# GNN kernel: first-hop phase limited to the tiles that hold edges, with matching semaphore counts, and the dynamic list loop reordered

A Trainium2 kernel in raw Bass, reviewed for correctness before it was run.

## The reference

~~~python
import numpy as np
import jax
import jax.numpy as jnp
def _softmax(x, axis=-1):
    return jax.nn.softmax(x, axis=axis)
def _gelu(x):
    return jax.nn.gelu(x, approximate=True)
def _silu(x):
    return jax.nn.silu(x)
def _sigmoid(x):
    return jax.nn.sigmoid(x)
def _layernorm(x, axis=-1, eps=1e-05):
    m = jnp.mean(x, axis=axis, keepdims=True)
    v = jnp.var(x, axis=axis, keepdims=True)
    return (x - m) / jnp.sqrt(v + eps)
def _scatter_add(tgt, idx, src, axis=0):
    return tgt.at[idx].add(src)
def _segment_sum(src, seg, n):
    return jax.ops.segment_sum(src, seg, n)
kernel_name = 'mk_gnn_resnorm_d1_gnn_r64_b60282'
def setup_inputs(seed: int=0):
    np.random.seed(seed)
    _w = jnp.asarray
    def _rec_inputs():
        import jax
        import jax.numpy as jnp
        _gk = jax.random.key(seed)
        x = -0.0002117 + 1 * jax.random.normal(jax.random.fold_in(_gk, 1), (100000, 256), jnp.float32)
        src = jax.random.randint(jax.random.fold_in(_gk, 2), (25000,), 0, 100000, jnp.int32)
        dst = jax.random.randint(jax.random.fold_in(_gk, 3), (25000,), 0, 100000, jnp.int32)
        _o = jnp.argsort(dst, stable=True)
        src = src[_o]
        dst = dst[_o]
        edge_weight = jax.random.uniform(jax.random.fold_in(_gk, 12), (25000,), jnp.float32, 0.0, 0.03125)
        return (x, src, dst, edge_weight)
    x, src, dst, edge_weight = _rec_inputs()
    def _L0_gnn_setup():
        import jax, jax.numpy as jnp
        import numpy as np
        N_NODES = 100000
        N_EDGES = 50000
        D_IN = 256
        N_BLOCKS = 4
        D_OUT = 256
        def _spmm(edge_src, edge_dst, edge_weight, feats, n_nodes):
            msgs = edge_weight[:, None] * feats[edge_src]
            return jax.ops.segment_sum(msgs, edge_dst, num_segments=n_nodes)
        key = jax.random.key(seed)
        ks = jax.random.split(key, 6)
        x = jax.random.normal(ks[0], (N_NODES, D_IN), dtype=jnp.float32)
        edge_src = jax.random.randint(ks[1], (N_EDGES,), 0, N_NODES, dtype=jnp.int32)
        edge_dst = jax.random.randint(ks[2], (N_EDGES,), 0, N_NODES, dtype=jnp.int32)
        edge_weight = jax.random.uniform(ks[3], (N_EDGES,), dtype=jnp.float32) / 32.0
        stdv_w = 1.0 / np.sqrt(D_OUT)
        shared_weight = jax.random.uniform(ks[4], (D_IN * N_BLOCKS, D_OUT), minval=-stdv_w, maxval=stdv_w, dtype=jnp.float32)
        stdv_b = 1.0 / np.sqrt(D_OUT)
        output_bias = jax.random.uniform(ks[5], (D_OUT,), minval=-stdv_b, maxval=stdv_b, dtype=jnp.float32)
        return {'x': x, 'edge_src': edge_src, 'edge_dst': edge_dst, 'edge_weight': edge_weight, 'shared_weight': shared_weight, 'output_bias': output_bias}
    _L0_gnn_all = _L0_gnn_setup()
    _L0_gnn_in = {k: v for k, v in _L0_gnn_all.items() if k in ('shared_weight', 'output_bias')}
    del _L0_gnn_all
    return {'x': x, 'src': src, 'dst': dst, 'edge_weight': edge_weight, 'L0_gnn_shared_weight': _L0_gnn_in['shared_weight'], 'L0_gnn_output_bias': _L0_gnn_in['output_bias']}
def reference(x, src, dst, edge_weight, L0_gnn_shared_weight, L0_gnn_output_bias):
    import jax
    import jax.numpy as jnp
    def _L0_gnn_ref(x, edge_src, edge_dst, edge_weight, shared_weight, output_bias):
        import jax, jax.numpy as jnp
        import numpy as np
        N_NODES = 100000
        N_EDGES = 50000
        D_IN = 256
        N_BLOCKS = 4
        D_OUT = 256
        def _spmm(edge_src, edge_dst, edge_weight, feats, n_nodes):
            msgs = edge_weight[:, None] * feats[edge_src]
            return jax.ops.segment_sum(msgs, edge_dst, num_segments=n_nodes)
        n_nodes, d_in = x.shape
        n_blocks = shared_weight.shape[0] // d_in
        feats = [x]
        cur = x
        for _ in range(n_blocks - 1):
            cur = _spmm(edge_src, edge_dst, edge_weight, cur, n_nodes)
            feats.append(cur)
        concat = jnp.concatenate(feats, axis=1)
        return concat @ shared_weight + output_bias
    x = _layernorm(x + _L0_gnn_ref(x, src, dst, edge_weight, L0_gnn_shared_weight, L0_gnn_output_bias), axis=-1)
    return x
_drawn_inputs = setup_inputs
def setup_inputs(seed=0):
    import zlib
    import numpy as np
    out = dict(_drawn_inputs(seed))
    spreads = {}
    factors = {'edge_weight': 25.137}
    for name, (base, spread) in spreads.items():
        noise = np.random.default_rng([zlib.crc32(name.encode()), seed]).standard_normal(out[name].shape)
        drawn = base * np.exp(spread * noise) if base else spread * noise
        out[name] = jnp.asarray(drawn.astype(out[name].dtype))
    for name, factor in factors.items():
        out[name] = (out[name] * factor).astype(out[name].dtype)
    return out
~~~

## The kernel before

This version passed the check below.

Parts that the change does not touch are left out, as marked.

~~~python
def gnn_program(nc, x, src, dst, edge_weight, weight, bias, out):
    import concourse.bass as bass
    from concourse import mybir
    from contextlib import ExitStack
    f32, i32, bf16 = mybir.dt.float32, mybir.dt.int32, mybir.dt.bfloat16
    ALU = mybir.AluOpType
    ACT = mybir.ActivationFunctionType
    N, D = x.shape
    E = src.shape[0]
    P = 128
    KC = D // P
    BLOCKS = weight.shape[0] // D
    EPS = 1e-5
    RPP = 4
    UROWS = P * RPP
    UNITS = N // UROWS
    TAIL_ROWS = N - UNITS * UROWS
    TAIL_RPP = 2
    TAIL_P = TAIL_ROWS // TAIL_RPP
    assert TAIL_P * TAIL_RPP == TAIL_ROWS and TAIL_P % 16 == 0
    STEP = 3
    RING = 2 * STEP
    PAIR, FOUR = 2, 4
    PAIRS = 2 * UNITS + 1
    EPT = P - 1
    G = 4
    Q = 2 * G
    FULL = E // EPT
    REST = E - FULL * EPT
    REAL = FULL + 1
    TILES = REAL + -REAL % Q
    SLOTS = 2 * P
    assert 0 < REST < EPT and P < FULL < SLOTS - 1 and TILES <= SLOTS - Q
    KEYED = FULL + 1
    ABSENT = 1 << 23
    CROWS = TILES * P
    FIELDS = 9
    A_UNIT = STEP
    A_STEPS = TILES // Q
    LIST_UNIT = A_UNIT + PAIR * A_STEPS
    LIST0 = 4
    LIST_STEPS = 5
    LIST_ALL = LIST0 + LIST_STEPS + 1
    B_UNIT = LIST_UNIT + PAIR * LIST_ALL + STEP
    B_STEPS = LIST_STEPS
    BRIDGE_UNIT = B_UNIT + FOUR * B_STEPS
    FIRST_GROUPS = 2 * LIST_STEPS
    C_UNIT = BRIDGE_UNIT + STEP
    D_UNIT = C_UNIT + PAIR * FIRST_GROUPS + FOUR
    D_STEPS = REAL // Q
    GROUPS_MIN = FIRST_GROUPS + 1
    GROUPS_MAX = TILES // G
    LATE0 = Q * D_STEPS
    assert D_UNIT + STEP * D_STEPS == UNITS
    ZERO_FILLS = TILES // G
    AHEAD0 = REAL - Q
    AHEAD_PARTS = ((AHEAD0, LATE0 - AHEAD0), (LATE0, 2), (LATE0 + 2, REAL - LATE0 - 2))
    A_FILLS = A_STEPS
    u_dram = nc.dram_tensor("u_rows", (CROWS + SLOTS * P, D), f32).ap()
    c1_dram = nc.dram_tensor("c1_rows", (CROWS, D), f32).ap()
    c2_dram = nc.dram_tensor("c2_rows", (CROWS, D), f32).ap()
    c2_list_dram = nc.dram_tensor("c2_list_rows", (CROWS, D), f32).ap()
    list_dram = nc.dram_tensor("listed_edges", (P * TILES, FIELDS), f32).ap()
    keys_out_dram = nc.dram_tensor("keys_out", (SLOTS * P,), f32).ap()
    keys_out2_dram = nc.dram_tensor("keys_out2", (SLOTS * P,), f32).ap()
    ahead_dram = nc.dram_tensor("ahead_rows", (Q * P, D), f32).ap()
    tail_keys_dram = nc.dram_tensor("tail_keys", (SLOTS, P), f32).ap()
    ctx = ExitStack()
    with ctx:
        def sb(name, shape, dt=f32):
            return ctx.enter_context(nc.sbuf_tensor(name, shape, dt))
        def pb(name):
            return ctx.enter_context(nc.psum_tensor(name, [P, 2 * D], f32))
        def sem(name):
            return ctx.enter_context(nc.semaphore(name))
# ... lines 76 to 208 left out
        LAST_PAIR = 2 * D_UNIT
# ... lines 210 to 320 left out
        late_shift = sem("late_shift")
        late_normed = sem("late_normed")
        late_out = sem("late_out")
        all_out = sem("all_out")
        ctx.enter_context(nc.allow_non_contiguous_dma(reason="a few hundred single keys"))
        block = ctx.enter_context(nc.Block())
        def until(eng, s, value):
            if not isinstance(value, int) or value > 0:
                eng.wait_ge(s, value)
        def group_count(eng):
            eng.wait_ge(groups_ready, 1)
            return eng.value_load(more_groups[0:1, 0:1], min_val=0, max_val=GROUPS_MAX - GROUPS_MIN) + GROUPS_MIN
        def late_count(eng):
# ... lines 334 to 366 left out
        def list_count(m, groups):
            return 16 * G * groups + (16 * G * A_STEPS if m >= 2 else 0)
        def tile_rows(table, t, n):
            return table[bass.ds(t * P, n * P), :].rearrange("(k p) d -> p k d", p=P)
        @block.sync
        def _(sp):
# ... lines 373 to 397 left out
            def zero_c2(k):
                sp.dma_start(c2_dram[bass.ds(k * UROWS, UROWS), :].rearrange("(p r) d -> p (r d)", r=RPP),
                             zeros[:, :]).then_inc(rows_ready, 16)
            def load_keys(a, half, place):
                until(sp, sel_ready, Q * a + G * half - 2 * G + 1)
                sp.dma_start(half_keys[(2 * place + half) % 3], keys_out_dram[bass.ds(a * (Q * P) + half * (G * P), G * P)].partition_broadcast(P)).then_inc(keys_loaded[half], 16)
            def store_c1(a, half):
                sp.wait_ge(sum_copied, Q * a + G * half + G)
                sp.dma_start(tile_rows(c1_dram, Q * a + G * half, G), sums[:, G * half:G * half + G, :]).then_inc(halves_stored[half], 16)
            def store_u(a, half):
                sp.wait_ge(u_copied, Q * a + G * half + G)
                sp.dma_start(tile_rows(u_dram, Q * a + G * half, G), u_out[:, G * half:G * half + G, :]).then_inc(u_stored[half], 16)
            def tile_keys(first, n):
                return bass.AP(dst.tensor, dst.offset + first, [[EPT, n], [1, P]])
            sp.dma_start(x_ring[0][:, :], unit_rows(x, 0)).then_inc(x_loaded[0], 16)
            sp.wait_ge(blank, 1)
            sp.dma_start(dst_i[1:P, 0, :], tile_keys(EPT - 1, P - 1)).then_inc(edges_loaded, 16)
            sp.dma_start(dst_i[0:FULL - P, 1, :], tile_keys(P * EPT - 1, FULL - P)).then_inc(edges_loaded, 16)
# ... lines 416 to 438 left out
            zeroed = A_FILLS
            def step_a(a, dense, place):
                more = not isinstance(a, int) or a < A_STEPS - 1
                store_behind(dense, 0)
# ... lines 443 to 468 left out
            for l in range(1, LIST_ALL):
                if l == 2:
                    for k in range(Q):
                        q = (AHEAD0 + k) % Q
                        sp.wait_ge(tailx_in[q], 16)
                        sp.dma_start(ahead_dram[k * P:(k + 1) * P, :], rows_in[q][:, :]).then_inc(rows_ready, 16)
                if l == LIST0 - 1:
                    sp.wait_ge(listed_copied, A_STEPS)
# ... lines 477 to 521 left out
            C_TILE = TILES + G * n_groups
# ... lines 523 to 597 left out
        def _(pool):
# ... lines 599 to 605 left out
            pool.iota(place_number[:, :], [[1, P]], base=0, channel_multiplier=0,
                      allow_small_or_imprecise_dtypes=True).then_inc(numbers_ready, 1)
            pool.iota(row_r[:, :, :], [[P * P, 2], [1, P]], base=0, channel_multiplier=P,
                      allow_small_or_imprecise_dtypes=True).then_inc(numbers_ready, 1)
            pool.iota(group_starts[:, :], [[G * EPT, GROUPS_MAX]], base=0, channel_multiplier=0,
                      allow_small_or_imprecise_dtypes=True).then_inc(numbers_ready, 1)
            pool.iota(position[:, :], [[EPT, SLOTS]], base=-1, channel_multiplier=1,
                      allow_small_or_imprecise_dtypes=True).then_inc(numbers_ready, 1)
            pool.iota(stored_limit[:, 0:LATE0], [[STEP * UROWS, D_STEPS], [0, Q]], base=UROWS * D_UNIT, channel_multiplier=0,
                      allow_small_or_imprecise_dtypes=True)
            pool.memset(stored_limit[:, LATE0:SLOTS], float(N)).then_inc(numbers_ready, 1)
            pool.iota(tile_rank[:, :], [[-1, LATE0]], base=LATE0, channel_multiplier=0,
                      allow_small_or_imprecise_dtypes=True).then_inc(numbers_ready, 1)
            pool.iota(spare_row[:, :], [[P, SLOTS]], base=CROWS, channel_multiplier=1,
                      allow_small_or_imprecise_dtypes=True).then_inc(numbers_ready, 1)
            pool.wait_ge(consts, 4)
            pool.affine_select(out=below[:, :], in_=below[:, :], compare_op=ALU.is_gt, fill=0.0,
# ... lines 623 to 630 left out
            def gather(dest, table, index, s):
                pool.indirect_dma_start(dest, None, table, bass.IndirectOffsetOnAxis(ap=index, axis=0),
                                        bounds_check=bound, oob_is_err=False).then_inc(s, 16)
            def scatter(table, source, index, s):
                pool.indirect_dma_start(table, bass.IndirectOffsetOnAxis(ap=index, axis=0), source, None,
                                        bounds_check=bound, oob_is_err=False).then_inc(s, 16)
            def gather_a(a, q, k):
                if q == 0:
                    pool.wait_ge(gather_staged, a + 1)
                    limit(N)
                if not isinstance(a, int) or a > 0:
                    pool.wait_ge(summed, Q * a - Q + q + 1)
                limit(N)
                gather(rows_in[q][:, :], x[:, :], gather_idx[k][:, q:q + 1], gathered[q])
            def look_up(a, q, k):
# ... lines 646 to 650 left out
                gather(tails_found[:, q, :], tail_keys_dram, table_idx[k][:, q:q + 1], table_done[q // G])
            def step_a(a, dense, place):
                last = isinstance(a, int) and a == A_STEPS - 1
                if isinstance(a, int) and a == 1:
# ... lines 655 to 665 left out
            for q in range(Q):
                look_up(A_STEPS - 1, q, (A_STEPS - 1) % 3)
            pool.wait_ge(tables_ready, 2)
            limit(N)
            pool.wait_ge(summed, TILES)
            limit(N)
            for k in range(Q):
                q = (AHEAD0 + k) % Q
                gather(rows_in[q][:, :], x[:, :], ahead_idx[:, k:k + 1], tailx_in[q])
            def list_group(g, k):
                pool.wait_ge(list_staged, g + 1)
                limit(P * TILES)
                for q in range(G):
# ... lines 679 to 686 left out
            def gather_b(q, k, staged, sums_before, from_dram):
                if staged is not None:
                    pool.wait_ge(gather_staged, staged)
                    limit(CROWS)
                pool.wait_ge(summed, sums_before)
                limit(CROWS)
                gather(rows_in[q][:, :], from_dram, gather_idx[k][:, q:q + 1], gathered[q])
            def scatter_c2(q, k, staged, copied):
                if staged is not None:
                    pool.wait_ge(scatter_staged, staged)
                    limit(CROWS)
                pool.wait_ge(sum_copied, copied)
                limit(CROWS)
                scatter(c2_dram[:, :], sums[:, q, :], scatter_idx[k][:, q:q + 1], c2_scattered[q // 2])
            for half in range(2):
                pool.wait_ge(halves_stored[half], 16 * A_STEPS)
                limit(CROWS)
            pool.wait_ge(rows_ready, 16 * (ZERO_FILLS + Q))
# ... lines 705 to 718 left out
            C_TILE = TILES + G * n_groups
            C_STAGED = A_STEPS + B_STEPS + 1 + G * (n_groups - FIRST_GROUPS)
            for q in range(G):
                pool.wait_ge(c2_scattered[q], 32 * B_STEPS + (32 * (n_groups - FIRST_GROUPS) if q < 2 else 0))
                limit(CROWS)
            for half in range(2):
                pool.wait_ge(u_stored[half], 16 * A_STEPS)
                limit(CROWS)
            def gather_c(n, k):
                pool.wait_ge(gather_staged, C_STAGED + n + 1)
                limit(CROWS)
                pool.wait_ge(summed, C_TILE + n - G + 1)
                limit(CROWS)
                gather(rows_in[k][:, :], c2_dram, gather_idx[0][:, k:k + 1], gathered[k])
# ... lines 733 to 752 left out
            LAG = 3 * G
# ... lines 754 to 816 left out
        def _(act):
            PAIR_AT = {FOUR: {q: q for q in range(Q)}, STEP: {0: 0, 1: 1, 2: 2, 4: 3, 5: 4, 6: 5},
                       PAIR: {0: 0, 2: 1, 4: 2, 6: 3}, 1: {0: 0, 4: 1}}
            LAST_PAIRS_AT = {1: 1, 2: 2, 3: 3, 5: 4, 6: 5, 7: 6}
            ROOTS_AT = {FOUR: {1: -1, 3: 0, 5: 1, 7: 2}, STEP: {2: -1, 4: 0, 7: 1}, PAIR: {2: -1, 6: 0}, 1: {4: -1}}
            ROWS_AT = {FOUR: {0: (-3, 1), 1: (-2, 0), 2: (-2, 1), 3: (-1, 0), 4: (-1, 1), 5: (0, 0), 6: (0, 1), 7: (1, 0)},
# ... lines 823 to 825 left out
            def copy_xT(p, rows=P):
# ... lines 827 to 829 left out
                view = [t[:, :].rearrange("p (q c) -> p q c", c=P)[:, :, 0:rows] for t in (columns, turned_bank(p)[0])]
                act.copy(view[0], view[1]).then_inc(xT_copied, 1)
            def roots(u, k, rows=P, tiles=RPP):
                act.wait_ge(var_ready, u + 1)
                act.activation(std[k][0:rows, 0:tiles], mean_var[k][0:rows, 0:tiles, 1], ACT.Sqrt,
# ... lines 835 to 870 left out
                    dense_slot(dense, q)
            def count_tiles(a, q):
                last = act.activation(sign_out[q][:, 0:KEYED], first_keys[:, :], ACT.Sign, scale=-1.0,
                                      bias=source_key[:, bass.ds(Q * a + q, 1)], accum_out=signs[:, bass.ds(Q * a + q, 1)])
                if q == Q - 1:
                    last.then_inc(signs_ready, 1)
            def carry_into(e, row, last_row, gathers, first=False):
                act.wait_ge(gathered[row], gathers)
                if first:
                    act.copy(rows_in[row][0:1, :], zeros[0:1, 0:D]).then_inc(carry_ready, 1)
                else:
                    act.wait_ge(summed, e)
                    act.copy(rows_in[row][0:1, :], last_row).then_inc(carry_ready, 1)
            def copy_sum(e, bank, k, stores=None, scatters=None):
                act.wait_ge(summed, e + 1)
                if stores is not None:
                    until(act, halves_stored[k // G], stores)
                if scatters is not None and k % 2 == 0:
                    until(act, c2_scattered[k // 2], scatters)
                act.copy(sums[:, k, :], ps_sum[bank][:, 0:D]).then_inc(sum_copied, 1)
            def copy_sums(j, k, stores):
                act.wait_ge(summed, 2 * j + 2)
                if k % G == 0:
                    until(act, halves_stored[k // G], stores)
                act.copy(sums[:, k:k + 2, :].rearrange("p k d -> p (k d)"), ps_sum[j % 2][:, :]).then_inc(sum_copied, 2)
            def copy_c1T(j):
                act.wait_ge(c1_turned, j + 1)
                until(act, u_psum, 2 * j - 2)
                act.copy(cT[j % 2][:, :], ps_u[0][:, :]).then_inc(c1T_copied, 1)
            act.dma_start(w_sb[:, 0:KC, :], weight[0:D, :].rearrange("(c p) n -> p c n", p=P)).then_inc(w0_loaded, 16)
            for k in range(2):
                act.dma_start(bias2[:, k * D:(k + 1) * D], bias.partition_broadcast(P)).then_inc(bias_loaded, 16)
            act.wait_ge(blank, 3)
            for table, ap in ((src_i, src), (w_l, edge_weight)):
                whole = ap[0:FULL * EPT].rearrange("(t c) -> t c", c=EPT)
# ... lines 906 to 914 left out
            for q in range(1, Q):
                dense_slot(first_step, q)
            act.wait_ge(first_keys_ready, 1)
            def step_a(a, dense, place):
                for q in range(Q):
                    e = Q * a + q
                    carry_into(e, q, ps_sum[(e - 1) // 2 % 2][0:1, (q + 1) % 2 * D:((q + 1) % 2 + 1) * D], 16 * a + 16, e == 0)
                    if q % 2 == 0 and e > 0:
                        copy_sums(e // 2 - 1, (q - 2) % Q, 16 * (a if q > 0 else a - 1))
                    if q % 2 == 1 and e > 2:
                        copy_c1T(e // 2 - 1)
                    dense_slot(dense, q)
                    count_tiles(a, q)
            each_a_step(step_a)
            for l in range(LIST_ALL):
                for q in range(Q):
                    if l == 0 and q == 0:
                        copy_sums(TILES // 2 - 1, Q - 2, None)
                    if l == 0 and q == 1:
                        copy_c1T(TILES // 2 - 1)
                    dense_slot(list_step(l), q)
            dense_step(bridge_b)
            for b in range(B_STEPS):
                for q in range(Q):
                    e = TILES + Q * b + q
                    carry_into(e, q, ps_sum[(q + 1) % 2][0:1, 0:D], 16 * (A_STEPS + b + 1), b == 0 and q == 0)
# ... lines 941 to 955 left out
            C_TILE = TILES + G * n_groups
            dense_step(bridge_c)
            for half in range(2):
                act.wait_ge(halves_stored[half], 16 * (A_STEPS + B_STEPS) + (16 * (n_groups - FIRST_GROUPS) if half == 0 else 0))
            for q in range(G):
                act.wait_ge(c2_scattered[q], 32 * B_STEPS + (32 * (n_groups - FIRST_GROUPS) if q < 2 else 0))
            def carry_c(g, k, first=False):
                carry_into(C_TILE + G * g + k, k, ps_sum[(k + 1) % 2][0:1, 0:D], 16 * (A_STEPS + B_STEPS + 2) + 16 * (n_groups - FIRST_GROUPS) + 16 * g, first)
            def copy_sum_c(n, k):
                until(act, t_psum, n - G + 1)
                copy_sum(C_TILE + n, k % 2, k)
            def copy_t(n, k):
                act.wait_ge(t_psum, n + 1)
                until(act, v_psum, n - 1)
                act.copy(tT[k % 2], ps_t[:, :]).then_inc(t_copied, 1)
            carry_c(0, 0, True)
            for n in range(G * FIRST_GROUPS):
# ... lines 973 to 990 left out
            def copy_ta(n, q):
                act.wait_ge(ta_psum, n + 1)
                until(act, cy_psum, n - 3)
                act.copy(cT_last[q % G][:, :], ps_tail[q % G][:, 0:D]).then_inc(ta_copied, 1)
            def c_roots(g, half):
                act.wait_ge(cvar_ready, g + 1)
# ... lines 997 to 1048 left out
        def _(pe):
# ... lines 1050 to 1089 left out
            def turn_lists(lists, done):
# ... lines 1091 to 1094 left out
                last.then_inc(done, 1)
            def sum_tile(e, bank, k, row):
                pe.wait_ge(sel_ready, e + 1)
                pe.wait_ge(carry_ready, e + 1)
                until(pe, sum_copied, e - 1)
                pe.matmul(ps_sum[bank][:, 0:D], sel[k][:, :], rows_in[row][:, :], start=True, stop=True).then_inc(summed, 1)
            for q in range(4):
                dense_slot(first_step, q)
# ... lines 1103 to 1106 left out
            pe.wait_ge(first_row_ready, 2)
            pe.matmul(ps_u[0][:, SLOTS:SLOTS + KEYED], first_row[:, :], key_in[:, 0:KEYED], start=True, stop=True).then_inc(spread, 1)
            for q in range(5, Q):
                dense_slot(first_step, q)
            def sum_first(e, q):
                pe.wait_ge(sel_ready, e + 1)
                pe.wait_ge(carry_ready, e + 1)
                if e % 2 == 0:
                    until(pe, sum_copied, e - 2)
                pe.matmul(ps_sum[e // 2 % 2][:, e % 2 * D:(e % 2 + 1) * D], sel[q % G][:, :], rows_in[q][:, :],
                          start=True, stop=True).then_inc(summed, 1)
            def turn_c1(j):
                pe.wait_ge(sum_copied, 2 * j + 2)
                until(pe, c1T_copied, j)
                for r in range(2):
                    for c in range(KC):
                        at = (r * KC + c) * P
                        last = pe.transpose(ps_u[0][:, at:at + P], sums[:, (2 * j + r) % Q, c * P:(c + 1) * P], ident[:, :])
                last.then_inc(c1_turned, 1)
            def multiply_u(e):
                j, r = e // 2, e % 2
                if e == 0:
                    pe.wait_ge(weights_loaded, 16)
                if r == 0:
                    pe.wait_ge(c1T_copied, j + 1)
                    until(pe, u_copied, 2 * j)
                for c in range(KC):
                    at = (r * KC + c) * P
                    last = pe.matmul(ps_u[1][:, r * D:(r + 1) * D], cT[j % 2][:, at:at + P], w_sb[:, KC + c, :],
                                     start=c == 0, stop=c == KC - 1)
                last.then_inc(u_psum, 1)
            def count_places(a):
                pe.wait_ge(active_ready, a + 1)
                until(pe, listed_copied, a)
                pe.matmul(ps_list[:, 0:Q], below[:, :], active8[:, :], start=True, stop=True).then_inc(counted, 1)
            def put_in_place(a, k, place):
                pe.wait_ge(to_place_ready, Q * a + k + 1)
                pe.matmul(ps_list[:, 64 + FIELDS * k:64 + FIELDS * (k + 1)], to_place[k][:, :], record[place][:, k, :],
                          start=True, stop=True).then_inc(placed, 1)
            def step_a(a, dense, place):
                if isinstance(a, int) and a == 3:
                    pe.wait_ge(tables_ready, 1)
                for q in range(Q):
                    e = Q * a + q
                    if q % 2 == 1 and e >= G:
                        multiply_u(e - G)
                    dense_slot(dense, q)
                    if q == 1 and a >= 3:
                        count_places(a - 3)
                    sum_first(e, q)
                    if q % 2 == 0 and e >= G:
                        multiply_u(e - G)
                    if q % 2 == 0 and e > 0:
                        turn_c1(e // 2 - 1)
                    if isinstance(a, int) and a == 0 and q == Q - 2:
                        pe.wait_ge(own_ready, 1)
                        turn_lists([[own_r[:, h, :] for h in range(2)]], lists_turned)
                    if isinstance(a, int) and a == 1 and q == Q - 2:
                        pe.wait_ge(later_ready, 1)
                        pe.matmul(ps_list[:, SLOTS:2 * SLOTS], ones[0:1, :], later[:, :], start=True, stop=True).then_inc(spread, 1)
                    if q >= G and (not isinstance(a, int) or a >= 3):
                        for k in (2 * (q - G), 2 * (q - G) + 1):
                            put_in_place(a - 3, k, place)
            each_a_step(step_a)
            for l in range(LIST_ALL):
                for q in range(Q):
                    if l == 0 and q in (1, 3):
                        multiply_u(TILES - G + q)
                    dense_slot(list_step(l), q)
                    if l == 0 and q in (0, 2):
                        multiply_u(TILES - G + q)
                    if l == 0 and q == 0:
                        turn_c1(TILES // 2 - 1)
                    if l < LIST0 - 1:
                        if q == 1:
                            count_places(A_STEPS + l - 3)
                        if q >= G:
                            for k in (2 * (q - G), 2 * (q - G) + 1):
                                put_in_place(A_STEPS + l - 3, k, (A_STEPS + l - 3) % 3)
                    if l == LIST0 - 1 and q == 0:
                        pe.wait_ge(active_ready, A_STEPS)
                        pe.wait_ge(u_copied, TILES)
                        pe.wait_ge(listed_copied, A_STEPS)
                        pe.matmul(ps_u[0][:, 0:SLOTS], ones[:, :], active[:, :], start=True, stop=True)
# ... lines 1191 to 1202 left out
            for q in range(Q):
                dense_slot(bridge_b, q)
                if q == 1:
                    pe.wait_ge(keys2_ready, 2)
                    for h in range(2):
                        pe.transpose(ps_u[0][:, h * P:(h + 1) * P], own_r[:, h, :], ident[:, :])
                    pe.matmul(ps_u[0][:, SLOTS:2 * SLOTS], first_row[:, :], key_in2[:, :], start=True, stop=True).then_inc(own2_back, 1)
            for b in range(B_STEPS):
                for q in range(Q):
                    dense_slot(b_step(b), q)
                    sum_tile(TILES + Q * b + q, q % 2, q % G, q)
                    if b == 2 and q == 3:
                        pe.wait_ge(late_ready, 1)
                        pe.matmul(ps_list[0:1, 0:LATE0], ones[:, 0:1], late_f[:, 0:LATE0], start=True, stop=True).then_inc(spread, 1)
            n_groups = group_count(pe)
            with pe.Fori(FIRST_GROUPS, n_groups) as g:
                for q in range(G):
                    sum_tile(TILES + G * g + q, q % 2, q, q)
            C_TILE = TILES + G * n_groups
# ... lines 1222 to 1235 left out
            def group_c(g, dense=None):
                for k in range(G):
# ... lines 1238 to 1245 left out
                    pe.wait_ge(own_loaded[k], 16 * g + 16)
                    pe.wait_ge(sum_copied, C_TILE + n + 1)
                    until(pe, t_copied, n)
                    turn_rows(ps_t, (own_c2[k], sums[:, k, :]), t_psum)
# ... lines 1250 to 1304 left out
        def _(dve):
            PAIR_AT = {FOUR: {q: q for q in range(Q)}, STEP: {1: 0, 2: 1, 3: 2, 5: 3, 6: 4, 7: 5},
# ... lines 1307 to 1430 left out
            def find_tails(q):
# ... lines 1432 to 1436 left out
                if q == 2:
                    dve.tensor_scalar(tail_node[:, :], tail_node_f[:, :], 0.0, None, ALU.add)
                    dve.tensor_scalar(ahead_idx[:, :], tail_node_f[:, AHEAD0:REAL], float(N - 1), None, ALU.min).then_inc(tables_ready, 1)
            def find_late(q):
                if q == 2:
# ... lines 1442 to 1445 left out
                if q == 4:
                    dve.scalar_tensor_tensor(out=late_f[:, :], in0=tail_node_f[:, :], scalar=float(N), in1=late_f[:, :],
                                             op0=ALU.is_lt, op1=ALU.mult).then_inc(late_ready, 1)
                    dve.wait_ge(late_ready, 1)
                if q == 5:
# ... lines 1451 to 1470 left out
                if q == 5:
                    split(own, P, 6)
                if q == 6:
                    after(dve.tensor_copy(fixed_parts[:, :, 5], part_f[:, :]), own_chain, steps_done)
                if q == 7:
                    dve.tensor_copy(place_number_h[:, :], place_number[:, :]).then_inc(tables_ready, 1)
            def select(e, k, keys_row, t, weights, keys):
                until(dve, summed, e - G + 1)
                dve.tensor_scalar(sel[k][:, :], keys_row, keys[:, bass.ds(t, 1)],
                                  weights[:, bass.ds(t, 1)], ALU.is_equal, ALU.mult).then_inc(sel_ready, 1)
            def copy_u(j, k, stores):
                dve.wait_ge(u_psum, 2 * j + 2)
                if k % G == 0:
                    until(dve, u_stored[k // G], stores)
                dve.tensor_tensor(u_out[:, k:k + 2, :].rearrange("p k d -> p (k d)"), ps_u[1][:, :], bias2[:, :],
                                  ALU.add).then_inc(u_copied, 2)
            def match_tail(a, q):
                dve.wait_ge(table_done[q // G], 16 * G * a + 16 * G)
                dve.scalar_tensor_tensor(out=match_out[q][:, :], in0=tails_found[:, q, :],
                                         scalar=source_key[:, bass.ds(Q * a + q, 1)], in1=place_number[:, :],
                                         op0=ALU.is_equal, op1=ALU.mult, accum_out=place_found[:, q:q + 1]).then_inc(matched, 1)
            def rows_found(a, place):
                cols = bass.ds(Q * a, Q)
                until(dve, placed, Q * (a - 1))
# ... lines 1495 to 1501 left out
                dve.scalar_tensor_tensor(out=active[:, cols], in0=place_found[:, :], scalar=0.0, in1=not_padding[:, cols],
                                         op0=ALU.is_gt, op1=ALU.mult).then_inc(active_ready, 1)
                dve.wait_ge(active_ready, a + 1)
                dve.tensor_scalar(inactive8[:, :], active8[:, :], -float(ABSENT), float(ABSENT), ALU.mult, ALU.add)
# ... lines 1506 to 1508 left out
            def mark_place(a, k):
# ... lines 1510 to 1512 left out
                dve.tensor_scalar(to_place[k][:, :], place_number_h[:, :], place8[:, k:k + 1], None,
                                  ALU.is_equal).then_inc(to_place_ready, 1)
            def copy_listed(a):
                dve.wait_ge(placed, Q * a + Q)
# ... lines 1517 to 1531 left out
                if 3 <= q < 7:
                    for k in (2 * (q - 3), 2 * (q - 3) + 1):
                        mark_place(a, k)
            def select_a(e, q, place):
                if q % G == 0:
                    dve.wait_ge(keys_loaded[q // G], 2 * e + 16 if q == 0 else 2 * e + 8)
                select(e, q % G, half_keys[(2 * place + q // G) % 3][:, q % G * P:(q % G + 1) * P], e, w1, key_in)
            def step_a(a, dense, place):
                last = isinstance(a, int) and a == A_STEPS - 1
                for q in range(Q):
                    e = Q * a + q
                    if q == 0 and not last:
                        stage_gathers(a + 1, (place + 1) % 3)
                    if q == 0 and (not isinstance(a, int) or a >= 4):
                        copy_listed(a - 4)
                    if q == 1 and (not isinstance(a, int) or a >= 1):
                        stage_look_up(a - 1, (place + 2) % 3)
                    if q < Q - 2:
                        select_a(e + 2, q + 2, place)
                    elif not last:
                        select_a(e + 2, q + 2 - Q, (place + 1) % 3)
                    if q % 2 == 1 and e >= 5:
                        copy_u((e - 5) // 2, (q - 5) % Q, 16 * (a if q >= 5 else a - 1))
                    dense_copy(dense, q)
                    if not isinstance(a, int) or a >= 2:
# ... lines 1557 to 1576 left out
            for a in range(A_STEPS):
                step_a(a, a_step(a), a % 3)
            def pass_tiles(g, k):
                for q in range(G):
                    last = dve.scalar_tensor_tensor(out=passed_out[G * k + q][:, 0:TILES + 1], in0=ends[:, 0:TILES + 1],
# ... lines 1582 to 1591 left out
            def take_entries(g, m, gathers):
                dve.wait_ge(list_in[m], list_count(m, gathers))
                part = entries[m][:, :].rearrange("p (q f) -> p q f", f=FIELDS)
                cols = bass.ds(G * g, G)
                dve.scalar_tensor_tensor(out=key_in2[:, cols], in0=part[:, :, 0], scalar=2.0 * P, in1=part[:, :, 1],
                                         op0=ALU.mult, op1=ALU.add)
                dve.scalar_tensor_tensor(out=src_row2[:, cols], in0=part[:, :, 7], scalar=float(P), in1=part[:, :, 8],
                                         op0=ALU.mult, op1=ALU.add)
                dve.scalar_tensor_tensor(out=own2_f[:, cols], in0=part[:, :, 5], scalar=float(P), in1=part[:, :, 6],
                                         op0=ALU.mult, op1=ALU.add)
                dve.tensor_tensor(w2[:, cols], part[:, :, 2], part[:, :, 3], ALU.add).then_inc(entries_blank, 1)
                dve.wait_ge(entries_blank, g + 1)
                dve.tensor_tensor(w2[:, cols], w2[:, cols], part[:, :, 4], ALU.add)
            dense, a = list_step(0), A_STEPS
            for q in range(Q):
                if q in (1, 3):
                    copy_u((TILES - 5 + q) // 2, Q - 5 + q, 16 * (A_STEPS - 1))
                if q == 0:
                    copy_listed(a - 4)
                if q == 1:
                    stage_look_up(a - 1, (a - 1) % 3)
                dense_copy(dense, q)
                match_tail(a - 2, q)
# ... lines 1615 to 1677 left out
                    g = FIRST_GROUPS - 2 + q // 2
                    take_entries(g, g % 4, g // 4 + 1)
                dense_slot(dense, q)
            n_groups = group_count(dve)
            with dve.Fori(FIRST_GROUPS, n_groups) as g:
                gathers = g - FIRST_GROUPS + FIRST_GROUPS // 4 + 1
                take_entries(g, FIRST_GROUPS % 4, gathers)
                pass_tiles(g + 1, 0)
                stage_list(g + 1, 0, FIRST_GROUPS % 4, gathers)
            dve.wait_ge(entries_blank, n_groups)
            dve.memset(w2[0:1, :], 1.0)
            dve.memset(src_row2[0:1, :], ABSENT).then_inc(listed_ready, 1)
            dve.wait_ge(listed_ready, 1)
            for q in range(Q):
                dve.wait_ge(gathered[q], 16 * A_STEPS)
            columns(gather_idx[0][:, :], src_row2, 0, Q).then_inc(gather_staged, 1)
            for q in range(G, Q):
# ... lines 1695 to 1720 left out
            for b in range(B_STEPS):
                for q in range(Q):
                    t = Q * b + q
                    if q == 0:
# ... lines 1725 to 1727 left out
                        for k in range(Q):
                            dve.wait_ge(gathered[k], 16 * (A_STEPS + b))
                        columns(gather_idx[(b + 1) % 2][:, :], src_row2, Q * b + Q, Q).then_inc(gather_staged, 1)
                    if q == Q - 2 and b + 1 < B_STEPS:
# ... lines 1732 to 1744 left out
            with dve.Fori(FIRST_GROUPS, n_groups) as g:
# ... lines 1746 to 1748 left out
                for q in range(G):
                    dve.wait_ge(c2_scattered[q // 2], 32 * (g - FIRST_GROUPS + B_STEPS))
                    columns(scatter_idx[B_STEPS % 2][:, q:q + 1], own2, G * g + q, 1).then_inc(scatter_staged, 1)
                    dve.wait_ge(gathered[q], 16 * (A_STEPS + B_STEPS + 1) + 16 * (g - FIRST_GROUPS))
                    columns(gather_idx[B_STEPS % 2][:, q:q + 1], src_row2, G * g + G + q, 1).then_inc(gather_staged, 1)
            C_TILE = TILES + G * n_groups
            C_GATHERS = 16 * (A_STEPS + B_STEPS + 1) + 16 * (n_groups - FIRST_GROUPS)
# ... lines 1756 to 1795 left out
            LAST_GROUP = (REAL - 1) // G
# ... lines 1797 to 1903 left out
_INS = ["x", "src", "dst", "edge_weight", "L0_gnn_shared_weight", "L0_gnn_output_bias"]
def kernel(**inputs):
# ... lines 1906 to 1911 left out
    for name in _INS:
        a = _np.ascontiguousarray(inputs[name])
        arrays[f"in_{name}"] = a
        args.append(nc.dram_tensor(f"in_{name}", a.shape, _mybir.dt.from_np(a.dtype), kind="ExternalInput").ap())
    out = nc.dram_tensor("out_rows", inputs["x"].shape, _mybir.dt.float32, kind="ExternalOutput").ap()
# ... lines 1917 to 1920 left out
~~~

## The change

The 25000 edges fill 197 tiles of 127, but the first hop ran 200 tiles so that every step held eight. The change drops the select, carry, sum, copy, transpose, multiply and store work for the three empty tiles. The last real tile's instructions raise each per-tile semaphore by four, so every later count still starts from `TILES`. In the dynamic list loop, `pass_tiles` moves ahead of `take_entries` to overlap the wait for the list gather, and `entries_blank` now counts both adds.

~~~diff
--- before.py
+++ after.py
@@ -29,8 +29,10 @@
     REST = E - FULL * EPT
     REAL = FULL + 1
     TILES = REAL + -REAL % Q
     SLOTS = 2 * P
+    EMPTY = TILES - REAL
+    assert EMPTY % 2 == 1 and EMPTY < G
     assert 0 < REST < EPT and P < FULL < SLOTS - 1 and TILES <= SLOTS - Q
     KEYED = FULL + 1
     ABSENT = 1 << 23
     CROWS = TILES * P
@@ -323,8 +325,10 @@
         late_out = sem("late_out")
         all_out = sem("all_out")
         ctx.enter_context(nc.allow_non_contiguous_dma(reason="a few hundred single keys"))
         block = ctx.enter_context(nc.Block())
+        def tiles_counted(e, n=1):
+            return n + EMPTY if e == REAL - 1 else n
         def until(eng, s, value):
             if not isinstance(value, int) or value > 0:
                 eng.wait_ge(s, value)
         def group_count(eng):
@@ -402,12 +406,14 @@
                 until(sp, sel_ready, Q * a + G * half - 2 * G + 1)
                 sp.dma_start(half_keys[(2 * place + half) % 3], keys_out_dram[bass.ds(a * (Q * P) + half * (G * P), G * P)].partition_broadcast(P)).then_inc(keys_loaded[half], 16)
             def store_c1(a, half):
                 sp.wait_ge(sum_copied, Q * a + G * half + G)
-                sp.dma_start(tile_rows(c1_dram, Q * a + G * half, G), sums[:, G * half:G * half + G, :]).then_inc(halves_stored[half], 16)
+                n = min(G, REAL - Q * a - G * half)
+                sp.dma_start(tile_rows(c1_dram, Q * a + G * half, n), sums[:, G * half:G * half + n, :]).then_inc(halves_stored[half], 16)
             def store_u(a, half):
                 sp.wait_ge(u_copied, Q * a + G * half + G)
-                sp.dma_start(tile_rows(u_dram, Q * a + G * half, G), u_out[:, G * half:G * half + G, :]).then_inc(u_stored[half], 16)
+                n = min(G, REAL - Q * a - G * half)
+                sp.dma_start(tile_rows(u_dram, Q * a + G * half, n), u_out[:, G * half:G * half + n, :]).then_inc(u_stored[half], 16)
             def tile_keys(first, n):
                 return bass.AP(dst.tensor, dst.offset + first, [[EPT, n], [1, P]])
             sp.dma_start(x_ring[0][:, :], unit_rows(x, 0)).then_inc(x_loaded[0], 16)
             sp.wait_ge(blank, 1)
@@ -668,8 +674,11 @@
             pool.wait_ge(tables_ready, 2)
             limit(N)
             pool.wait_ge(summed, TILES)
             limit(N)
+            for q in range(Q - EMPTY, Q):
+                pool.wait_ge(gathered[q], 16 * A_STEPS)
+                limit(N)
             for k in range(Q):
                 q = (AHEAD0 + k) % Q
                 gather(rows_in[q][:, :], x[:, :], ahead_idx[:, k:k + 1], tailx_in[q])
             def list_group(g, k):
@@ -873,15 +882,15 @@
                 last = act.activation(sign_out[q][:, 0:KEYED], first_keys[:, :], ACT.Sign, scale=-1.0,
                                       bias=source_key[:, bass.ds(Q * a + q, 1)], accum_out=signs[:, bass.ds(Q * a + q, 1)])
                 if q == Q - 1:
                     last.then_inc(signs_ready, 1)
-            def carry_into(e, row, last_row, gathers, first=False):
+            def carry_into(e, row, last_row, gathers, first=False, tiles=1):
                 act.wait_ge(gathered[row], gathers)
                 if first:
                     act.copy(rows_in[row][0:1, :], zeros[0:1, 0:D]).then_inc(carry_ready, 1)
                 else:
                     act.wait_ge(summed, e)
-                    act.copy(rows_in[row][0:1, :], last_row).then_inc(carry_ready, 1)
+                    act.copy(rows_in[row][0:1, :], last_row).then_inc(carry_ready, tiles)
             def copy_sum(e, bank, k, stores=None, scatters=None):
                 act.wait_ge(summed, e + 1)
                 if stores is not None:
                     until(act, halves_stored[k // G], stores)
@@ -891,13 +900,16 @@
             def copy_sums(j, k, stores):
                 act.wait_ge(summed, 2 * j + 2)
                 if k % G == 0:
                     until(act, halves_stored[k // G], stores)
-                act.copy(sums[:, k:k + 2, :].rearrange("p k d -> p (k d)"), ps_sum[j % 2][:, :]).then_inc(sum_copied, 2)
+                n = min(2, REAL - 2 * j)
+                act.copy(sums[:, k:k + n, :].rearrange("p k d -> p (k d)"),
+                         ps_sum[j % 2][:, 0:n * D]).then_inc(sum_copied, tiles_counted(2 * j + n - 1, n))
             def copy_c1T(j):
                 act.wait_ge(c1_turned, j + 1)
                 until(act, u_psum, 2 * j - 2)
-                act.copy(cT[j % 2][:, :], ps_u[0][:, :]).then_inc(c1T_copied, 1)
+                n = min(2, REAL - 2 * j)
+                act.copy(cT[j % 2][:, 0:n * D], ps_u[0][:, 0:n * D]).then_inc(c1T_copied, 1)
             act.dma_start(w_sb[:, 0:KC, :], weight[0:D, :].rearrange("(c p) n -> p c n", p=P)).then_inc(w0_loaded, 16)
             for k in range(2):
                 act.dma_start(bias2[:, k * D:(k + 1) * D], bias.partition_broadcast(P)).then_inc(bias_loaded, 16)
             act.wait_ge(blank, 3)
@@ -917,9 +929,11 @@
             act.wait_ge(first_keys_ready, 1)
             def step_a(a, dense, place):
                 for q in range(Q):
                     e = Q * a + q
-                    carry_into(e, q, ps_sum[(e - 1) // 2 % 2][0:1, (q + 1) % 2 * D:((q + 1) % 2 + 1) * D], 16 * a + 16, e == 0)
+                    if e < REAL:
+                        carry_into(e, q, ps_sum[(e - 1) // 2 % 2][0:1, (q + 1) % 2 * D:((q + 1) % 2 + 1) * D], 16 * a + 16, e == 0,
+                                   tiles_counted(e))
                     if q % 2 == 0 and e > 0:
                         copy_sums(e // 2 - 1, (q - 2) % Q, 16 * (a if q > 0 else a - 1))
                     if q % 2 == 1 and e > 2:
                         copy_c1T(e // 2 - 1)
@@ -927,12 +941,8 @@
                     count_tiles(a, q)
             each_a_step(step_a)
             for l in range(LIST_ALL):
                 for q in range(Q):
-                    if l == 0 and q == 0:
-                        copy_sums(TILES // 2 - 1, Q - 2, None)
-                    if l == 0 and q == 1:
-                        copy_c1T(TILES // 2 - 1)
                     dense_slot(list_step(l), q)
             dense_step(bridge_b)
             for b in range(B_STEPS):
                 for q in range(Q):
@@ -1113,13 +1123,13 @@
                 pe.wait_ge(carry_ready, e + 1)
                 if e % 2 == 0:
                     until(pe, sum_copied, e - 2)
                 pe.matmul(ps_sum[e // 2 % 2][:, e % 2 * D:(e % 2 + 1) * D], sel[q % G][:, :], rows_in[q][:, :],
-                          start=True, stop=True).then_inc(summed, 1)
+                          start=True, stop=True).then_inc(summed, tiles_counted(e))
             def turn_c1(j):
                 pe.wait_ge(sum_copied, 2 * j + 2)
                 until(pe, c1T_copied, j)
-                for r in range(2):
+                for r in range(min(2, REAL - 2 * j)):
                     for c in range(KC):
                         at = (r * KC + c) * P
                         last = pe.transpose(ps_u[0][:, at:at + P], sums[:, (2 * j + r) % Q, c * P:(c + 1) * P], ident[:, :])
                 last.then_inc(c1_turned, 1)
@@ -1133,9 +1143,9 @@
                 for c in range(KC):
                     at = (r * KC + c) * P
                     last = pe.matmul(ps_u[1][:, r * D:(r + 1) * D], cT[j % 2][:, at:at + P], w_sb[:, KC + c, :],
                                      start=c == 0, stop=c == KC - 1)
-                last.then_inc(u_psum, 1)
+                last.then_inc(u_psum, tiles_counted(e))
             def count_places(a):
                 pe.wait_ge(active_ready, a + 1)
                 until(pe, listed_copied, a)
                 pe.matmul(ps_list[:, 0:Q], below[:, :], active8[:, :], start=True, stop=True).then_inc(counted, 1)
@@ -1152,9 +1162,10 @@
                         multiply_u(e - G)
                     dense_slot(dense, q)
                     if q == 1 and a >= 3:
                         count_places(a - 3)
-                    sum_first(e, q)
+                    if e < REAL:
+                        sum_first(e, q)
                     if q % 2 == 0 and e >= G:
                         multiply_u(e - G)
                     if q % 2 == 0 and e > 0:
                         turn_c1(e // 2 - 1)
@@ -1169,15 +1180,11 @@
                             put_in_place(a - 3, k, place)
             each_a_step(step_a)
             for l in range(LIST_ALL):
                 for q in range(Q):
-                    if l == 0 and q in (1, 3):
-                        multiply_u(TILES - G + q)
                     dense_slot(list_step(l), q)
-                    if l == 0 and q in (0, 2):
-                        multiply_u(TILES - G + q)
                     if l == 0 and q == 0:
-                        turn_c1(TILES // 2 - 1)
+                        multiply_u(REAL - 1)
                     if l < LIST0 - 1:
                         if q == 1:
                             count_places(A_STEPS + l - 3)
                         if q >= G:
@@ -1473,18 +1480,19 @@
                 if q == 6:
                     after(dve.tensor_copy(fixed_parts[:, :, 5], part_f[:, :]), own_chain, steps_done)
                 if q == 7:
                     dve.tensor_copy(place_number_h[:, :], place_number[:, :]).then_inc(tables_ready, 1)
-            def select(e, k, keys_row, t, weights, keys):
+            def select(e, k, keys_row, t, weights, keys, tiles=1):
                 until(dve, summed, e - G + 1)
                 dve.tensor_scalar(sel[k][:, :], keys_row, keys[:, bass.ds(t, 1)],
-                                  weights[:, bass.ds(t, 1)], ALU.is_equal, ALU.mult).then_inc(sel_ready, 1)
+                                  weights[:, bass.ds(t, 1)], ALU.is_equal, ALU.mult).then_inc(sel_ready, tiles)
             def copy_u(j, k, stores):
                 dve.wait_ge(u_psum, 2 * j + 2)
                 if k % G == 0:
                     until(dve, u_stored[k // G], stores)
-                dve.tensor_tensor(u_out[:, k:k + 2, :].rearrange("p k d -> p (k d)"), ps_u[1][:, :], bias2[:, :],
-                                  ALU.add).then_inc(u_copied, 2)
+                n = min(2, REAL - 2 * j)
+                dve.tensor_tensor(u_out[:, k:k + n, :].rearrange("p k d -> p (k d)"), ps_u[1][:, 0:n * D], bias2[:, 0:n * D],
+                                  ALU.add).then_inc(u_copied, tiles_counted(2 * j + n - 1, n))
             def match_tail(a, q):
                 dve.wait_ge(table_done[q // G], 16 * G * a + 16 * G)
                 dve.scalar_tensor_tensor(out=match_out[q][:, :], in0=tails_found[:, q, :],
                                          scalar=source_key[:, bass.ds(Q * a + q, 1)], in1=place_number[:, :],
@@ -1534,9 +1542,10 @@
                         mark_place(a, k)
             def select_a(e, q, place):
                 if q % G == 0:
                     dve.wait_ge(keys_loaded[q // G], 2 * e + 16 if q == 0 else 2 * e + 8)
-                select(e, q % G, half_keys[(2 * place + q // G) % 3][:, q % G * P:(q % G + 1) * P], e, w1, key_in)
+                select(e, q % G, half_keys[(2 * place + q // G) % 3][:, q % G * P:(q % G + 1) * P], e, w1, key_in,
+                       tiles_counted(e))
             def step_a(a, dense, place):
                 last = isinstance(a, int) and a == A_STEPS - 1
                 for q in range(Q):
                     e = Q * a + q
@@ -1546,9 +1555,10 @@
                         copy_listed(a - 4)
                     if q == 1 and (not isinstance(a, int) or a >= 1):
                         stage_look_up(a - 1, (place + 2) % 3)
                     if q < Q - 2:
-                        select_a(e + 2, q + 2, place)
+                        if e + 2 < REAL:
+                            select_a(e + 2, q + 2, place)
                     elif not last:
                         select_a(e + 2, q + 2 - Q, (place + 1) % 3)
                     if q % 2 == 1 and e >= 5:
                         copy_u((e - 5) // 2, (q - 5) % Q, 16 * (a if q >= 5 else a - 1))
@@ -1599,14 +1609,14 @@
                                          op0=ALU.mult, op1=ALU.add)
                 dve.scalar_tensor_tensor(out=own2_f[:, cols], in0=part[:, :, 5], scalar=float(P), in1=part[:, :, 6],
                                          op0=ALU.mult, op1=ALU.add)
                 dve.tensor_tensor(w2[:, cols], part[:, :, 2], part[:, :, 3], ALU.add).then_inc(entries_blank, 1)
-                dve.wait_ge(entries_blank, g + 1)
-                dve.tensor_tensor(w2[:, cols], w2[:, cols], part[:, :, 4], ALU.add)
+                dve.wait_ge(entries_blank, 2 * g + 1)
+                dve.tensor_tensor(w2[:, cols], w2[:, cols], part[:, :, 4], ALU.add).then_inc(entries_blank, 1)
             dense, a = list_step(0), A_STEPS
             for q in range(Q):
-                if q in (1, 3):
-                    copy_u((TILES - 5 + q) // 2, Q - 5 + q, 16 * (A_STEPS - 1))
+                if q == 1:
+                    copy_u(REAL // 2, Q - G, 16 * (A_STEPS - 1))
                 if q == 0:
                     copy_listed(a - 4)
                 if q == 1:
                     stage_look_up(a - 1, (a - 1) % 3)
@@ -1680,12 +1690,13 @@
                 dense_slot(dense, q)
             n_groups = group_count(dve)
             with dve.Fori(FIRST_GROUPS, n_groups) as g:
                 gathers = g - FIRST_GROUPS + FIRST_GROUPS // 4 + 1
+                pass_tiles(g + 1, 0)
                 take_entries(g, FIRST_GROUPS % 4, gathers)
-                pass_tiles(g + 1, 0)
+                dve.wait_ge(entries_blank, 2 * g + 2)
                 stage_list(g + 1, 0, FIRST_GROUPS % 4, gathers)
-            dve.wait_ge(entries_blank, n_groups)
+            dve.wait_ge(entries_blank, 2 * n_groups)
             dve.memset(w2[0:1, :], 1.0)
             dve.memset(src_row2[0:1, :], ABSENT).then_inc(listed_ready, 1)
             dve.wait_ge(listed_ready, 1)
             for q in range(Q):
~~~

## The check

The check is the build for the chip, then a run in the instruction-level simulator with its race detector on. The run must end, and the outputs must be finite and agree with the reference within bounds. The ways it can end:

A. it passes
B. a data race: two accesses to the same memory (SBUF, PSUM or DRAM) that nothing orders, a PSUM bank conflict among them
C. a semaphore race: a wait that different increments can meet, or an increment or clear that is not ordered with a wait and can change what the wait sees
D. deadlock or hang: instructions wait on each other for ever, whether the build finds the cycle, the simulator stops, or the run times out
E. NaN or inf turns up in an output or on the way
F. wrong values: finite, but they differ from the reference by more than the check allows
G. a read of memory that was never written or still holds another tile's data, or an access out of bounds
H. the build refuses the kernel: no space, an operand or instruction that the hardware rules do not allow, or a check of the builder such as low-precision accumulation
I. the chip stops the program with an error

## The review, before the run

Numbers: `FULL` = 196, `REST` = 108, `REAL` = 197, `TILES` = 200, `EMPTY` = 3, `A_STEPS` = 25. The last step is a = 24, and its real tiles are e = 192..196 (q = 0..4). Step indices must be Python integers, because `ps_sum[e // 2 % 2]` indexes a list. So `e < REAL` and `min(...)` are decided at build time on ACT, PE and DVE. SP's `step_a` is assumed to be driven the same way.

**Per-tile counts**
- `sel_ready`: `select_a(e + 2, ...)` last runs at q = 2 for tile 196 and adds 4, giving 200.
- `carry_ready`: 196 single increments plus 4 from tile 196, giving 200.
- `summed`: `sum_first(196)` adds `tiles_counted(196)` = 4, giving 200. The next `sel[0]` write (e = 200) waits for 197, which proves tile 196's matmul is done.
- `sum_copied`: `copy_sums(98, 4, ...)` at q = 6 has n = 1 and adds `tiles_counted(196, 1)` = 4. Earlier pairs end on odd tiles, so they add 2. Total 200.
- `u_psum`: `multiply_u(195)` is at a = 24, q = 7. `multiply_u(REAL - 1)` in list step 0 adds 4, giving 200.
- `u_copied`: step 24 ends with j = 97. `copy_u(REAL // 2, Q - G, ...)` is j = 98, k = 4, and adds 4, giving 200. PE's visible `pe.wait_ge(u_copied, TILES)` holds.
- `c1_turned` and `c1T_copied` now end at 99 instead of 100. The largest visible wait on each is 99, for j = 98.

**Progress in the last step**
PE sums tile 196 at q = 4. ACT copies it at q = 6, PE turns one block at q = 6, and ACT copies that at q = 7 after `u_psum` ≥ 194. PE multiplies in list step 0, and DVE copies at q = 1. No wait points backwards.

**PSUM**
- `ps_sum[0]` is next written by e = 200, which waits `sum_copied` ≥ 199. Only `copy_sums(98)` can meet that.
- `multiply_u(196)` waits `u_copied` ≥ 196 before writing `ps_u[1]`.
- The n = 1 copies read only columns 0:256, which were written.

**Row buffers**
Pool still gathers tiles 197..199 into `rows_in[5..7]`, and ACT no longer waits for them. The look-ahead gathers reuse those buffers first. The added `pool.wait_ge(gathered[q], 16 * A_STEPS)` for q = 5..7 orders the two DMAs. It also keeps the next use of `gathered` from overlapping an open one.

**Stores**
The last half stores n = 1: `sums[:, 4:5, :]` and `u_out[:, 4:5, :]`, each still adding 16. Shapes agree. Rows of tiles 197..199 in `c1_dram` and `u_dram` now stay unwritten. Sources and destinations lie in tiles up to 196, `REST < EPT` closes the last segment there, and `AHEAD_PARTS` ends at `REAL`. A late load of a full group of four from `u_dram` would read NaN; its code is not shown, but the visible bounds use `REAL`.

**List loop**
`take_entries` issues exactly 2g+1 increments before its wait for 2g+1, and 2g+2 by its end. `entries[m]` is protected by `dve.wait_ge(entries_blank, 2 * g + 2)` before `stage_list`. The memset of `w2` follows `2 * n_groups`, so it is ordered after every second add. `pass_tiles` reads `ends`, not the gathered entries.

The moved call loses one barrier. `stage_list` of one trip is now followed directly by `pass_tiles` of the next, without the wait inside `take_entries`. About 5530 active edges are expected, at 508 per group, which is most likely 11 groups and one trip from `FIRST_GROUPS` = 10. Even with two trips, this should be a same-engine read followed by a write.

**Numerics**
Real tiles see the same operations on the same data. Empty tiles contributed nothing to any output.

The place that deserves least trust is the unseen late reader of `u_dram`, followed by `stage_list`'s hidden body after the reorder.

A 0.73, B 0.07, C 0.03, D 0.04, E 0.02, F 0.03, G 0.05, H 0.02, I 0.01

Forecast: A

## The result

The version passed the check.

## An earlier try

An earlier version of this change failed with a data race:

~~~text
RaceCondition: Single-core race (core 0)
WRITE(entries2) without proper synchronization with prior op READ(entries2) which is DVE instruction #2020, but this WRITE is only synchronized with DVE instructions through #2019.
Prior Instruction I-24637 : DVE TensorTensor wait:S[entries_blank]>=R[DVE_tmp_24584] out=[dt.float32@w2_set:R[DVE_tmp_24634][[256, 128], [1, 4]]] in=[dt.float32@w2_set:R[DVE_tmp_24634][[256, 128], [1, 4]], dt.float32@entries2_set+4:[[36, 128], [9, 4]]] op=AluOpType.add 
Current Instruction I-24642 : DVE TensorCopy wait:S[passes_ready]>=R[DVE_tmp_24639] out=[dt.float32@entries2_set:[[36, 128], [1, 36]]] in=[dt.float32@blank_entries_set:[[36, 128], [1, 36]]] 
~~~

From that version to this one:

~~~diff
--- before.py
+++ after.py
@@ -1604,20 +1604,20 @@
                 part = entries[m][:, :].rearrange("p (q f) -> p q f", f=FIELDS)
                 cols = bass.ds(G * g, G)
                 dve.scalar_tensor_tensor(out=key_in2[:, cols], in0=part[:, :, 0], scalar=2.0 * P, in1=part[:, :, 1],
                                          op0=ALU.mult, op1=ALU.add)
                 dve.scalar_tensor_tensor(out=src_row2[:, cols], in0=part[:, :, 7], scalar=float(P), in1=part[:, :, 8],
                                          op0=ALU.mult, op1=ALU.add)
                 dve.scalar_tensor_tensor(out=own2_f[:, cols], in0=part[:, :, 5], scalar=float(P), in1=part[:, :, 6],
                                          op0=ALU.mult, op1=ALU.add)
                 dve.tensor_tensor(w2[:, cols], part[:, :, 2], part[:, :, 3], ALU.add).then_inc(entries_blank, 1)
-                dve.wait_ge(entries_blank, g + 1)
-                dve.tensor_tensor(w2[:, cols], w2[:, cols], part[:, :, 4], ALU.add)
+                dve.wait_ge(entries_blank, 2 * g + 1)
+                dve.tensor_tensor(w2[:, cols], w2[:, cols], part[:, :, 4], ALU.add).then_inc(entries_blank, 1)
             dense, a = list_step(0), A_STEPS
             for q in range(Q):
                 if q == 1:
                     copy_u(REAL // 2, Q - G, 16 * (A_STEPS - 1))
                 if q == 0:
                     copy_listed(a - 4)
                 if q == 1:
                     stage_look_up(a - 1, (a - 1) % 3)
                 dense_copy(dense, q)
@@ -1687,20 +1687,21 @@
                 if q % 2 == 0:
                     g = FIRST_GROUPS - 2 + q // 2
                     take_entries(g, g % 4, g // 4 + 1)
                 dense_slot(dense, q)
             n_groups = group_count(dve)
             with dve.Fori(FIRST_GROUPS, n_groups) as g:
                 gathers = g - FIRST_GROUPS + FIRST_GROUPS // 4 + 1
                 pass_tiles(g + 1, 0)
                 take_entries(g, FIRST_GROUPS % 4, gathers)
+                dve.wait_ge(entries_blank, 2 * g + 2)
                 stage_list(g + 1, 0, FIRST_GROUPS % 4, gathers)
-            dve.wait_ge(entries_blank, n_groups)
+            dve.wait_ge(entries_blank, 2 * n_groups)
             dve.memset(w2[0:1, :], 1.0)
             dve.memset(src_row2[0:1, :], ABSENT).then_inc(listed_ready, 1)
             dve.wait_ge(listed_ready, 1)
             for q in range(Q):
                 dve.wait_ge(gathered[q], 16 * A_STEPS)
             columns(gather_idx[0][:, :], src_row2, 0, Q).then_inc(gather_staged, 1)
             for q in range(G, Q):
                 if q == 6:
                     dve.wait_ge(listed_turned, 1)
~~~

## Which parts matter

Each of these was run through the same check:

- the change without its part at lines 1117 to 1156 (from `start=True, stop=True).then_inc(summed, 1)`) of the kernel before: failed with a data race ("RaceCondition: Single-core race (core 0) / READ(rows_in5) without proper synchronization with prior op WRITE(rows_in5) that updates gathered5 to 400, but this READ only waited on gathered5 >= 384. The prior op is SDMA packets on SWDGE queue 0 (qPoolDynamic) engines 0,1,2,3,4,5,6,7,8,9,10,11,12,13,14,15 (#379 on engine 0). / Prior Instruction I-2901 :  PL DMACopy out=[dt.float32@rows_in5_set:[[256, 128], [1, 256]]] in=[dt.float32@in_x_set:[[256, 100000], [1, 256]], dt.int32@gather_idx0_set+5:[[8, 128], [1, 1]], R[Pool_bound]] queue=qPoolDynamic mode=Copy ")
- the change without its part at lines 1538 to 1687 (from `select(e, q % G, half_keys[(2 * place + q // G) % 3][:, q % G * P:(q %`) of the kernel before: was refused by the build ("ValueError: Grouped output dimensions ["k", "d"] are not adjacent in the input /   line 1925, in kernel: gnn_program(nc, *args, out) /   line 1311, in gnn_program: @block.vector")

## Why

**Counts jumped by the last real tile.** With `REAL` = 197 and `TILES` = 200, tile 196 is trip a = 24, q = 4. `tiles_counted(196)` is 1 + `EMPTY` = 4, so `sel_ready`, `carry_ready`, `summed` and `u_psum` go from 196 to 200. For `sum_copied` and `u_copied` the last pair has n = 1 and also adds 4, again reaching 200. Later phases start counting from `TILES`, so they see the old totals. By count, leaving `summed` at 197 would strand `pool.wait_ge(summed, TILES)`, which stands before the look-ahead gathers and the later phases' gathers (not run).

**A jump also satisfies waits for skipped tiles.** Once tile 196 has counted 4, a wait for 198 passes although nothing was done for tile 197. So each step that such a count used to hold back for that tile must go too, or get another guard; Pool's gathers for tiles 197 to 199 stay.

The run without lines 1117 to 1156 shows this. That part holds PE's jumped counts, the clamp in `turn_c1` and the `if e < REAL:` before `sum_first(e, q)`. PE then sums tile 197 (a = 24, q = 5), and `sel_ready` and `carry_ready` already let it through. ACT no longer makes the carry for that tile, and that carry held the only wait on `gathered[5]` shown between that gather and the matmul.

The detector reported a READ of `rows_in5` against the WRITE that brings `gathered5` to 400. The READ had waited only for 384. These are 16 · 25 and 16 · 24, the gathers of trips a = 24 and a = 23. That the reader is PE's matmul is an inference from the counts; the message does not name it.

**Row buffers 5 to 7.** Pool still gathers tiles 197 to 199. `AHEAD0` = 189, so the look-ahead gathers for k = 0, 1, 2 write `rows_in[5]`, `[6]`, `[7]`. The change adds `pool.wait_ge(gathered[q], 16 * A_STEPS)` for exactly those three, in place of the order that ACT's carry and PE's sum used to give. Removing that wait was not run.

**Clamped sizes and call sites.** `n = min(2, REAL - 2 * j)` is valid up to j = 98, where n = 1. The old call at q = 3 gave j = (200 − 5 + 3) // 2 = 99, so n = −1 and the slice `u_out[:, 6:5, :]`. The run without lines 1538 to 1687 restores that call, and the build refused it in the vector block with "Grouped output dimensions ["k", "d"] are not adjacent in the input". The link to j = 99 is read from the code. That run stopped at the build, so it tells nothing about the skipped selects or the `entries_blank` lines it also left out.

**The list loop.** The earlier try decides this place. `pass_tiles` had moved ahead of `take_entries`, and a copy of blank entries into `entries2` (10 % 4 = 2) waited on `passes_ready`. The increment of `passes_ready` is not shown; taking it to be in `pass_tiles`, while `pass_tiles` stood between the two its completion came after the second add. After the move it came before.

No wait then ordered the read of `part[:, :, 4]` by that add before the copy, and the tool reported the write as synchronized only through the instruction before it. The final version lets the second add increment `entries_blank` and places `dve.wait_ge(entries_blank, 2 * g + 2)` before `stage_list`. The other waits follow: `2 * g + 1` inside, `2 * n_groups` after the loop.

**Not settled.** Rows of tiles 197 to 199 in `c1_dram` and `u_dram` are no longer written by the first hop's stores. The finite outputs show that no NaN from them reached a result on this input. The number of trips of the dynamic loop is not shown. About 5530 active edges at 508 per group suggests one trip, so the order from `stage_list` of one trip to `pass_tiles` of the next may not have been exercised.

## On a chip

The code takes `n_groups` from the data, so a pass on this input leaves runs with more trips of the list loop open. The Trainium skill's page "Trainium Kernel Development and Optimization" says compute semaphores increment by 1, while this code raises some by 4 and the version before already raised some by 2; the build and simulator accepted it, and no chip run is shown.

## The review in hindsight

The forecast was right. Two steps decided it. The review counted every jumped semaphore to 200, and it tied the added Pool wait to `rows_in[5..7]`, of which the run with the PE part left out shows `rows_in5` read with its last gather unordered. It also named one of the lines that separate this version from the earlier try: "`entries[m]` is protected by `dve.wait_ge(entries_blank, 2 * g + 2)` before `stage_list`."

One step was weak. On the order between trips it wrote "Even with two trips, this should be a same-engine read followed by a write", as if that were a reason for safety, though it still listed "`stage_list`'s hidden body after the reorder" among the places of least trust. The earlier try was refused for exactly such a pair: a VectorE read of `entries2` followed by a VectorE write. The likely single trip was a reason for a low chance of failure, but being on one engine was not.

## What to carry to other kernels

When empty work is skipped and the last real item raises a semaphore by several, every wait inside the jumped range passes at once, so remove or guard each consumer of the skipped items on every engine in the same change. List which waits the skipped work used to perform for others, such as on a gather still in flight, and put them back where the buffer is next used. When two calls swap places, check which completion wait used to cover the last read: in the earlier try the detector demanded a wait between a read and a later write on the same engine.
